# A change to a kernel

A Trainium2 kernel in raw Bass. Each change is traced through the code before it is run; then its result is given, and at the end why.

## The inputs

From the reference program:

~~~python
kernel_name = 'mk_adaln_d1_jaxref_r8_2b9e6b'
~~~

The reference program's inputs, by name, type and shape:

~~~text
L0_attn_x: float32 [16, 512, 128]
L0_attn_ln_g: float32 [128]
L0_attn_ln_b: float32 [128]
L0_attn_Wq: float32 [128, 1024]
L0_attn_Wk: float32 [128, 1024]
L0_attn_Wv: float32 [128, 1024]
L0_attn_Wo: float32 [1024, 128]
L0_ffn_w_gate: float32 [352, 128]
L0_ffn_w_up: float32 [352, 128]
L0_ffn_w_down: float32 [128, 352]
L0_c: float32 [16, 128]
L0_wmod: float32 [128, 768]
~~~

## The kernel

This version passes the check below. Parts that the changes do not touch are left out, as marked.

~~~python
from contextlib import ExitStack
import numpy as np
import concourse.bass as bass
from concourse import mybir
F32 = mybir.dt.float32
I32 = mybir.dt.int32
ALU = mybir.AluOpType
ACT = mybir.ActivationFunctionType
AX_X = mybir.AxisListType.X
P = 128
B = 16
NC = 4
D = 128
H = 16
HP = H // 2
DH = 64
R = 8
# ... lines 18 to 22 left out
SCALE = 0.125
# ... lines 24 to 30 left out
GB_N = 4
G = B // GB_N
T = GB_N * NC
HB = 32
# ... lines 35 to 40 stand in the diff
    eng.sem_inc(passed, 1)
class Chain:
    def __init__(self, eng, sem):
        self.eng, self.sem, self.n, self.base = eng, sem, 0, 0
# ... lines 45 to 48 left out
    def wait(self, n=None):
        self.eng.wait_ge(self.sem, self.base + (self.n if n is None else n))
# ... lines 51 to 53 left out
def make_identity(nc, pool, ident, sem, count, value=1.0):
# ... lines 55 to 58 left out
def bcast(ap, dim, n):
    a = ap.unsqueeze(dim)
    shape = list(a.shape)
    shape[dim] = n
    return a.to_broadcast(shape)
def token_stats(nc, ch, x, raw, mv, done, passed):
    for t in range(NC):
        ch.inc(nc.vector.bn_stats(raw[:, t], x[:, t]))
    wait_apart(ch.eng, ch.sem, ch.base + ch.n, passed)
    for t in range(NC):
        last = nc.vector.bn_aggr(mv[:, t], raw[:, t:t + 1])
    last.then_inc(done, 1)
# ... lines 71 to 74 left out
class HiddenInput:
# ... lines 76 to 79 left out
        at = 0
# ... lines 81 to 95 left out
        at = slice(n * GB_N, (n + 1) * GB_N)
# ... lines 97 to 104 left out
    def vector(self, dve, ch, k, i, passed):
        V, x, md = self.nc.vector, self.x[i], self.md[i]
# ... lines 107 to 118 left out
def front_pass(nc, x, ln_g, ln_b, c, wmod, s_mod, s_c, s_xnt, s_base):
    with ExitStack() as ctx:
        sb = lambda name, shape, dt=F32: ctx.enter_context(nc.sbuf_tensor("f_" + name, shape, dt))
        ps = lambda name, shape: ctx.enter_context(nc.psum_tensor("f_" + name, shape, F32))
        sem = lambda name: ctx.enter_context(nc.semaphore("f_" + name))
        S = 4
# ... lines 125 to 143 left out
        x_in, md_in, saved = ([sem(f"{n}{s}") for s in range(S)] for n in ("x_in", "md_in", "saved"))
        stat_ok, rstd_ok, nm_ok, hat_ok, pool_chain = (
            [sem(f"{n}{k}") for k in range(2)] for n in ("stat_ok", "rstd_ok", "nm_ok", "hat_ok", "pool_chain"))
        nhalf_ok, dve_chain, passed = sem("nhalf_ok"), sem("dve_chain"), sem("passed")
# ... lines 148 to 159 left out
        with nc.Block() as block:
            @block.sync
            def _(sp):
# ... lines 163 to 166 left out
                def store(b, s):
                    sp.wait_ge(evac_ok, b + 1)
                    sp.dma_start(s_xnt[b], xt[s][:]).then_inc(saved[s], 16)
                    sp.dma_start(s_c[b], cm[s][:]).then_inc(saved[s], 16)
                    sp.dma_start(s_base[b], bs[s][:]).then_inc(saved[s], 16)
# ... lines 172 to 193 left out
                for s in range(S):
                    sp.wait_ge(saved[s], STORES * (B // S + 1))
            @block.gpsimd
            def _(pool):
# ... lines 198 to 200 left out
                def rsqrt(b, s, k):
                    wait_apart(pool, stat_ok[k], b + 1, passed)
# ... lines 203 to 213 left out
            def _(act):
# ... lines 215 to 227 left out
                def evacuate(b, s, i):
                    act.wait_ge(saved[s], (b - s) * (STORES // S) + STORES)
# ... lines 230 to 246 left out
            def _(pe):
# ... lines 248 to 273 left out
            def _(dve):
# ... lines 275 to 293 left out
                def make_xn(b, s, product):
                    dve.wait_ge(hat_ok[1], b + 1)
                    scaled = ch.inc(nc.vector.tensor_tensor(ns[s][:], ns[s][:], bcast(lng[:], 1, NC), ALU.mult))
# ... lines 297 to 338 left out
def fp4_blocks(nc, ch, jobs):
    last = {}
    def each(instruction, first=False):
# ... lines 342 to 345 left out
    V = nc.vector
# ... lines 347 to 354 left out
    for k, (v, amax, scale, inv, step, done) in enumerate(jobs):
        ch.wait(last[k])
        V.tensor_tensor(v, v, bcast(scale, 2, QB), ALU.mult).then_inc(done, 1)
# ... lines 358 to 379 left out
def ffn_pass(nc, s_wgu, s_wdn, s_mod, s_x1, s_h, out):
    with ExitStack() as ctx:
        sb = lambda name, shape, dt=F32: ctx.enter_context(nc.sbuf_tensor("m_" + name, shape, dt))
        ps = lambda name, shape: ctx.enter_context(nc.psum_tensor("m_" + name, shape, F32))
        sem = lambda name: ctx.enter_context(nc.semaphore("m_" + name))
# ... lines 385 to 390 left out
        S = 4
# ... lines 392 to 408 left out
        p_y = ps("py", [P, NC, D])
        ident_ok, w_dma, w_turned, w_ok = (sem(n) for n in ("ident_ok", "w_dma", "w_turned", "w_ok"))
        x_in = [sem(f"x_in{s}") for s in range(S)]
        saved = [sem(f"saved{s}") for s in range(2)]
        nhalf_ok, dve_chain, passed = (sem(n) for n in ("nhalf_ok", "dve_chain", "passed"))
# ... lines 414 to 426 left out
        with nc.Block() as block:
            @block.sync
            def _(sp):
# ... lines 430 to 433 left out
                def store(b, s):
                    sp.wait_ge(y_ok, b + 1)
                    sp.dma_start(out[b].rearrange("(c p) d -> p c d", p=P), ys[s % 2][:]).then_inc(saved[s % 2], 16)
# ... lines 437 to 453 left out
                for s in range(2):
                    sp.wait_ge(saved[s], 16 * (B // 2 + 1))
            @block.gpsimd
            def _(pool):
# ... lines 458 to 462 left out
            def _(act):
# ... lines 464 to 472 left out
                def turned(b, s):
                    for k, (at, n) in enumerate(FI_CHUNKS):
                        act.wait_ge(hht_mm, b * NW + (k + 1))
                        nc.scalar.activation(hht[s % 2][0:n, k], p_hht[(NW * s + k) % 2][0:n], ACT.Copy).then_inc(hht_ok, 1)
# ... lines 477 to 491 left out
            def _(pe):
# ... lines 493 to 537 left out
            def _(dve):
                ch = Chain(dve, dve_chain)
                for s in range(2):
                    dve.sem_inc(saved[s], 16)
                def finish(b, s):
                    dve.wait_ge(y_mm, b + 1)
                    dve.wait_ge(saved[s % 2], (b - s % 2) * 8 + 16)
                    ch.link(nc.vector.tensor_tensor(ys[s % 2][:], p_y[:], gb[s][:].to_broadcast([P, NC, D]), ALU.mult))
                    nc.vector.tensor_tensor(ys[s % 2][:], ys[s % 2][:], xs[s][:], ALU.add).then_inc(y_ok, 1)
                def combine(b, s):
                    dve.wait_ge(up_ok, b * NC + NC)
                    nc.vector.tensor_tensor(hh[s % 2][:], sg[s % 2][:], up[s % 2][:], ALU.mult).then_inc(hh_ok, 1)
# ... lines 550 to 575 left out
NQ = T * HP
RING = 8
class Units:
    def __init__(self, eng, banks, filled, emptied, passed):
        self.eng, self.banks, self.filled, self.emptied, self.passed = eng, banks, filled, emptied, passed
        self.n, self.base = 0, 0
    def fill(self, k=1, apart=False):
        at = [self.banks[(self.n + i) % RING] for i in range(k)]
        self.n += k
        if not (isinstance(self.base, int) and self.n <= RING):
            if apart:
                wait_apart(self.eng, self.emptied, self.base + (self.n - RING), self.passed)
            else:
                self.eng.wait_ge(self.emptied, self.base + (self.n - RING))
        return at if k > 1 else at[0]
    def empty(self):
        bank = self.banks[self.n % RING]
# ... lines 593 to 598 stand in the diff
        if apart:
            wait_apart(self.eng, self.emptied, self.base + mark, self.passed)
        else:
            self.eng.wait_ge(self.emptied, self.base + mark)
def attention_pass(nc, Wq, Wk, Wv, Wo, w_gate, w_up, w_down, s_mod, s_c, s_xnt, s_base, s_x1, s_wgu, s_wdn, s_h):
    with ExitStack() as ctx:
        sb = lambda name, shape, dt=F32: ctx.enter_context(nc.sbuf_tensor("a_" + name, shape, dt))
        sem = lambda name: ctx.enter_context(nc.semaphore("a_" + name))
        ident, decay = sb("ident", [P, P]), sb("decay", [P, P])
        wk, wv = sb("wk", [P, H, DH]), sb("wv", [P, H, DH])
        wo = sb("wo", [P, HP, D])
        solve = sb("solve", [P, 2 * NQ * HB + 2 * HB])
        halves = solve[:, HB:HB + 2 * NQ * HB].rearrange("p (z q c) -> p z q c", z=2, c=HB)
        kept, gram = halves[:, 0], halves[:, 1]
# ... lines 613 to 621 stand in the diff
        wkt, wvt, wqt = (blocks[:, i].rearrange("p (h m) -> p h m", m=P) for i in (1, 3, 5))
        recip, root, half = sb("recip", [P, 2, HB]), sb("root", [P, 2, HB]), sb("half", [P, 2, HB])
        outer_all = sb("outer", [P, 4 * KEPT * HB])
        cg = [sb(f"cg{i}", [P, NC, D]) for i in range(2)]
        cc = sb("cc", [P, T, D])
        xa, xb, xc = (sb(n, [P, T, D]) for n in ("xa", "xb", "xc"))
# ... lines 628 to 631 left out
        fp4_tmp = [w_tmp[:, FI * i:FI * i + FI] for i in range(3)]
        fp4_tmp = [w_tmp[:, 3 * FI + NBI * i:3 * FI + NBI * i + NBI] for i in range(3)] + fp4_tmp
# ... lines 634 to 642 stand in the diff
        ident_ok, w_in, consts_ok = sem("ident_ok"), sem("w_in"), sem("consts_ok")
        filled, emptied, units_ok = sem("filled"), sem("emptied"), sem("units_ok")
        cg_in, cg_used = [sem(f"cg_in{i}") for i in range(2)], sem("cg_used")
        cc_in, cc_used = sem("cc_in"), sem("cc_used")
        lead_in, lead_out = sem("lead_in"), sem("lead_out")
# ... lines 648 to 654 stand in the diff
        free, kept_free = (x.rearrange("p q c -> p (q c)") for x in (gram, kept))
        n_x, n_md = GB_N * NC * D, GB_N * 2 * D
# ... lines 657 to 663 left out
        def rows(s, half):
            return slice(s * DH, s * DH + DH) if half is None else slice(s * DH + half * HB, s * DH + half * HB + HB)
        def beside(first, second):
# ... lines 667 to 673 stand in the diff
                self.pe.wait_ge(w_in, 16 * 4)
                for w in (wk, wv, None):
# ... lines 676 to 682 left out
            def gram_stage(self, g):
                def load_and_scale(tp):
                    bb = tp // 2
                    if tp % 2 == 0:
                        self.pe.wait_ge(cg_in[bb % 2], (g * 2 + (bb // 2 + 1)) * 16)
                    for i in range(2):
                        for half in range(2):
                            bank = self.u.fill()
                            last = nc.tensor.matmul(bank[:], cg[bb % 2][:, 2 * (tp % 2) + i], wk[:, 8 * half:8 * half + 8, :].rearrange("p h d -> p (h d)"),
                                                    start=True, stop=True)
                            self.done(last)
# ... lines 694 to 699 stand in the diff
                            for s in range(2):
                                h = 2 * (4 * half + i) + s
                                last = nc.tensor.matmul(bank[rows(s, None), i * P:(i + 1) * P].rearrange("p (t c) -> p t c", t=2), wk[:, h, :],
# ... lines 703 to 718 stand in the diff
            def kept_free(self):
                self.u.need(self.u.mark())
                self.pe.sem_inc(kept_read, 1)
            def to_problems(self, src, mark):
                self.u.need(mark)
                for jb in range(HB // 4):
                    bank = self.u.fill()
# ... lines 726 to 731 stand in the diff
                    bank = self.u.fill()
                    for i in range(4):
# ... lines 734 to 740 stand in the diff
                self.at["lead"] = self.u.mark()
            def scale_rows(self, k, stationary, moving):
# ... lines 743 to 749 left out
                last.then_inc(filled, 2)
                return self.u.mark()
            def squares(self, k, half, mask, known):
# ... lines 753 to 763 left out
                last.then_inc(filled, 4)
                return self.u.mark()
            def schur(self, g):
# ... lines 767 to 772 left out
                for k in range(NQ // 32):
                    if k + 1 < NQ // 32:
# ... lines 775 to 781 stand in the diff
                self.at["sback"] = self.u.mark()
            def assemble(self, g):
# ... lines 784 to 793 left out
            def moments(self, src, mark):
                if mark is not None:
                    self.u.need(mark)
                for tb in range(T // 4):
                    bank = self.u.fill()
                    for i in range(4):
# ... lines 800 to 806 stand in the diff
                    bank = self.u.fill()
                    for i in range(4):
                        for s in range(2):
                            h = 2 * (4 * half + i) + s
# ... lines 811 to 817 stand in the diff
                    two = self.u.fill(2)
                    for b in range(2):
                        for i in range(4):
                            hp = 4 * k + i
                            last = nc.tensor.matmul(two[b][:, i * P:(i + 1) * P].rearrange("p (t r) -> p t r", r=R), w[rows(b, None), hp, :],
# ... lines 823 to 829 stand in the diff
                    two = self.u.fill(2, apart=True)
                    for i in range(8):
                        for c in range(4):
                            for s in range(2):
                                q = 32 * k + 8 * c + i
                                last = nc.tensor.matmul(two[s][32 * c:32 * c + R, i * DH:(i + 1) * DH], src[rows(s, None), q, :],
                                                        pair[rows(s, None), q, :], start=True, stop=True)
# ... lines 837 to 886 stand in the diff
                        bank = self.u.fill()
# ... lines 888 to 894 stand in the diff
                    if c:
                        nc.tensor.matmul(bank[:].rearrange("p (b d) -> p b d", d=D), decay[:],
                                         xb[:].rearrange("p (b c) d -> p b c d", c=NC)[:, :, c - 1],
                                         start=True, stop=False, skip_group_check=True)
                    for bb in range(GB_N):
                        t = NC * bb + c
                        last = nc.tensor.matmul(bank[:, bb * P:(bb + 1) * P], xc[:, t], xa[:, t], start=(c == 0), stop=True,
# ... lines 902 to 920 stand in the diff
                pass
            def move(self, out, view, scale=1.0):
                nc.scalar.activation(out, view, ACT.Copy, scale=scale).then_inc(emptied, 1)
            def flag(self, sem_):
                self.act.wait_ge(emptied, self.u.base + self.u.n)
                self.act.sem_inc(sem_, 1)
# ... lines 927 to 931 left out
            def gram_stage(self, g):
                def ck_units(tp):
                    for i in range(2):
                        for half in range(2):
                            bank = self.u.empty()
                            self.move(ck[tp % 2][:, i, BANK * half:BANK * half + BANK], bank[:])
                def g_units(tp):
                    for half in range(2):
                        bank = self.u.empty()
                        of = lambda x: x.rearrange("p (t h) c -> p h t c", h=HP)[:, 4 * half:4 * half + 4, 2 * tp:2 * tp + 2]
                        columns = bank[:].rearrange("p (h t c) -> p h t c", t=2, c=DH)
# ... lines 943 to 964 stand in the diff
                for s in range(2):
                    bank = self.u.empty()
# ... lines 967 to 972 left out
            def solved(self, dst, scale=1.0):
                self.scale_rows(0)
                for k in range(NQ // 32):
                    if k + 1 < NQ // 32:
                        self.scale_rows(k + 1)
# ... lines 978 to 984 stand in the diff
                self.solved(pair[:].rearrange("p q (z c) -> p q z c", z=2))
            def tiles(self, dst):
# ... lines 987 to 1082 stand in the diff
            def _(sp):
                sp.dma_start(wk[:], Wk.rearrange("k (h d) -> k h d", h=H)).then_inc(w_in, 16)
                sp.dma_start(wv[:], Wv.rearrange("k (h d) -> k h d", h=H)).then_inc(w_in, 16)
                sp.dma_start(xa[:, 0:HP, :], Wq.rearrange("k (h d) -> k h d", h=HP)).then_inc(w_in, 16)
                sp.dma_start(wo[:], Wo.rearrange("(h p) n -> p h n", p=P)).then_inc(w_in, 16)
                def load_c(g, which):
                    for bb in which:
                        sp.wait_ge(cg_used, g * GB_N + bb + 1)
                        sp.dma_start(cg[bb % 2][:], s_c[g * GB_N + bb]).then_inc(cg_in[bb % 2], 16)
                def load_cc(g):
                    sp.wait_ge(cc_used, g + 1)
# ... lines 1094 to 1101 stand in the diff
                        sp.dma_start(base_in[:], s_base[b]).then_inc(base_ok, 16)
# ... lines 1103 to 1114 stand in the diff
                load_c(0, range(2))
                for w, (buf, at, n) in zip((w_gate,) * NW + (w_up,) * NW, ffn_w):
                    sp.dma_start(buf[0:n], w[at:at + n, :]).then_inc(ffn_w_in, 16)
                sp.dma_start(ffn_wd, w_down).then_inc(ffn_w_in, 16)
                load_c(0, range(2, GB_N))
                load_c(1, range(2))
                load_cc(0)
                sp.wait_ge(ffn_w_ok, 1)
# ... lines 1123 to 1138 stand in the diff
                for n in range(G - 1):
                    hidden.store(sp, n, n % 2, n + 1, s_h)
                    if n + 2 < G - 1:
# ... lines 1142 to 1144 left out
                sp.wait_ge(hidden.stored, 16 * (G - 1))
                sp.wait_ge(saved, 16 * B + 16 * GB_N)
                sp.wait_ge(ffn_w_saved, 16 * (2 * NW + 1))
            @block.gpsimd
            def _(pool):
# ... lines 1150 to 1152 left out
                pool.sem_inc(consts_ok, 1)
                nc.gpsimd.memset(nhalf[:], -0.5).then_inc(nhalf_ok, 1)
                pool.wait_ge(nhalf_ok, 1)
                nc.gpsimd.memset(half[:], 0.5).then_inc(nhalf_ok, 1)
                pool.wait_ge(nhalf_ok, 2)
                def roots(n):
                    for i, (a, b) in enumerate(ROOTS):
                        pool.wait_ge(pivots_ok, n * 3 + (i - 2))
                        nc.gpsimd.tensor_tensor(root[:, :, a:b], recip[:, :, a:b], half[:, :, a:b], ALU.pow).then_inc(roots_ok, 1)
                def combine(g):
                    for bb in range(GB_N):
                        b, y = g * GB_N + bb, xc[:, NC * bb:NC * bb + NC]
                        pool.wait_ge(y_out, b + 1)
                        pool.wait_ge(base_ok, b * 32 + 32)
# ... lines 1167 to 1180 stand in the diff
                run(act, Scalar(act))
            @block.tensor
            def _(pe):
                pe.wait_ge(consts_ok, 1)
                run(pe, Tensor(pe))
            @block.vector
            def _(dve):
# ... lines 1188 to 1194 stand in the diff
                def factor(block_, n, done):
                    m = by_columns(block_)
# ... lines 1197 to 1229 left out
                    inverse = pivot(0, settled)
                    for j in range(HB):
                        end = KEPT if j < KEPT else HB
                        ch.wait(inverse)
                        if j + 1 in (ROOTS[0][1], ROOTS[1][1]):
                            dve.sem_inc(pivots_ok, 1)
# ... lines 1236 to 1252 left out
                        if j + 1 < KEPT:
                            inverse = pivot(j + 1, settled)
                            add(j, "left", left)
                            add(j, "right", right)
                        elif j + 1 == KEPT:
                            settled = add(j, "right", right)
                            add(j, "left", left)
                            inverse = pivot(j + 1, settled)
                        elif j + 1 < HB:
                            settled = add(j, "near", near)
                            add(j, "left", left)
                            inverse = pivot(j + 1, settled)
                    ch.wait(inverse)
                    dve.sem_inc(pivots_ok, 1)
# ... lines 1267 to 1270 left out
                    V.tensor_tensor(m[:, :, KEPT:HB, KEPT:HB], m[:, :, KEPT:HB, KEPT:HB], bcast(root[:, :, KEPT:HB], 2, KEPT), ALU.mult).then_inc(done, 1)
                def lead(g):
                    dve.wait_ge(lead_in, g + 1)
                    factor(lead_blocks, g * 2 + 1, lead_out)
                def schur(g):
                    dve.wait_ge(schur_in, g + 1)
                    factor(schur_blocks, g * 2 + 2, schur_out)
                def orthogonalise(g):
                    dve.wait_ge(basis_in, g + 1)
                    for k in range(R):
                        u = basis[:, k]
                        sq = prod[:, 0:2 * DH].rearrange("p (s d) -> p s d", s=2)
                        ch.link(V.tensor_tensor(sq, u, u, ALU.mult))
# ... lines 1284 to 1289 stand in the diff
                            pr = prod[:, 0:n * 2 * DH].rearrange("p (n s d) -> p n s d", s=2, d=DH)
                            ch.link(V.tensor_tensor(wvec[:], u, bcast(dinv[:, :, k], 2, DH), ALU.mult))
                            ch.link(V.tensor_tensor(pr.rearrange("p n s d -> p n (s d)"), rest.rearrange("p n s d -> p n (s d)"),
                                                    bcast(wvec[:].rearrange("p s d -> p (s d)"), 1, n), ALU.mult))
                            ch.link(V.tensor_reduce(dots[:, 0:n], pr, op=ALU.add, axis=AX_X))
                            for s in range(2):
# ... lines 1296 to 1305 stand in the diff
                ch.link(last)
                dve.wait_ge(ident_ok, 2)
# ... lines 1308 to 1321 left out
                dve.sem_inc(ffn_w_ok, 1)
# ... lines 1323 to 1335 left out
def build(nc, x, ln_g, ln_b, Wq, Wk, Wv, Wo, w_gate, w_up, w_down, c, wmod, out):
    scratch = lambda name, shape: nc.dram_tensor(name, shape, F32).ap()
    s_mod = scratch("s_mod", (B, NMOD, D))
    s_c, s_xnt, s_base, s_x1 = (scratch(n, (B, P, NC, D)) for n in ("s_c", "s_xnt", "s_base", "s_x1"))
# ... lines 1340 to 1346 left out
def kernel(**inputs):
# ... lines 1348 to 1351 left out
    for name in _INS:
        a = np.ascontiguousarray(inputs[name])
        arrays[f"in_{name}"] = a
        args.append(nc.dram_tensor(f"in_{name}", a.shape, mybir.dt.from_np(a.dtype), kind="ExternalInput").ap())
# ... lines 1356 to 1359 left out
~~~

## The check

Each version is built for the chip and then run in the instruction-level simulator with its race detector on. The run must end, and the outputs must be finite and agree with the reference within bounds. A version can fail by a data race, a semaphore race, a deadlock, NaN or inf, wrong values, a read of memory that it has not written, or a refusal by the build. The simulator fills memory that was never written with NaN and refuses most reads of bytes that still belong to an earlier tile.

## Change 1, to the kernel above

~~~diff
--- before.py
+++ after.py
@@ -35,6 +35,7 @@
 KEPT = 16
 FACTOR_LINKS = 9 * HB + 6
 ROOTS = ((0, 16), (16, 28), (28, HB))
+LENGTHS = ((0, 6), (6, R))
 BANK = 512
 def wait_apart(eng, sem, count, passed):
     eng.wait_ge(sem, count)
@@ -593,6 +594,8 @@
         self.n += 1
         self.eng.wait_ge(self.filled, self.base + self.n)
         return bank
+    def skip(self, k):
+        self.n += k
     def mark(self):
         return self.n
     def need(self, mark, apart=False):
@@ -613,9 +616,9 @@
         eyes = [solve[:, 0:HB], solve[:, HB + 2 * NQ * HB:2 * HB + 2 * NQ * HB]]
         work, pair = sb("work", [P, NQ, HB]), sb("pair", [P, NQ, DH])
         scaled = sb("scaled", [P, NQ // 2, DH])
-        leads = pair[:, NQ // 2:NQ, :].rearrange("p q (z c) -> p (q z) c", z=2)
+        leads = scaled[:].rearrange("p q (z c) -> p (q z) c", z=2)
         minus = [sb(f"minus{h}", [P, P]) for h in range(2)]
-        ck = [pair[:, 32 * i:32 * i + 32, :].rearrange("p (t h) c -> p t (h c)", t=2) for i in range(2)]
+        ck = [work[:, NQ // 2 * i:NQ // 2 * (i + 1), :].rearrange("p (t h) c -> p t (h c)", t=2) for i in range(2)]
         blocks = sb("blocks", [P, 7, HB * HB])
         by_columns = lambda x: x.rearrange("p b (c r) -> p b c r", r=HB)
         lead_blocks, schur_blocks = blocks[:, 0:3:2], blocks[:, 4:7:2]
@@ -634,9 +637,9 @@
         ya, yb = (sb(n, [P, NQ, R]) for n in ("ya", "yb"))
         basis = sb("basis", [P, R, 2, DH])
         norm, dinv, dots = sb("norm", [P, 2]), sb("dinv", [P, 2, R]), sb("dots", [P, R, 2])
-        wvec = sb("wvec", [P, 2, DH])
+        wvec, length = sb("wvec", [P, 2, DH]), sb("length", [P, 2, R])
         prod = outer_all
-        xnt = [sb(f"xnt{i}", [P, NC, D]) for i in range(2)]
+        xnt = [sb(f"xnt{i}", [P, NC, D]) for i in range(GB_N)]
         base_in, ga = sb("base_in", [P, NC, D]), sb("ga", [P, 1, D])
         nhalf = sb("nhalf", [P, GB_N, NC])
         banks = [ctx.enter_context(nc.psum_tensor(f"a_bank{i}", [P, BANK], F32)) for i in range(RING)]
@@ -648,7 +651,8 @@
         pivots_ok, roots_ok = sem("pivots_ok"), sem("roots_ok")
         schur_in, schur_out = sem("schur_in"), sem("schur_out")
         basis_in, basis_out = sem("basis_in"), sem("basis_out")
-        xnt_in, xnt_used = [sem(f"xnt_in{i}") for i in range(2)], sem("xnt_used")
+        xnt_in, xnt_used = [sem(f"xnt_in{i}") for i in range(GB_N)], sem("xnt_used")
+        norms_ok, lengths_ok = sem("norms_ok"), sem("lengths_ok")
         base_ok, y_out, x1_ok, saved = sem("base_ok"), sem("y_out"), sem("x1_ok"), sem("saved")
         ffn_w_in, ffn_w_ok, ffn_w_saved = sem("ffn_w_in"), sem("ffn_w_ok"), sem("ffn_w_saved")
         pool_chain, dve_chain, passed = sem("pool_chain"), sem("dve_chain"), sem("passed")
@@ -667,7 +671,7 @@
             return bass.AP(first.tensor, first.offset, [first.ap[0], [second.offset - first.offset, 2], first.ap[1]])
         class Tensor:
             def __init__(self, pe):
-                self.pe, self.u, self.at = pe, Units(pe, banks, filled, emptied, passed), {}
+                self.pe, self.u, self.at, self.order = pe, Units(pe, banks, filled, emptied, passed), {}, []
             def done(self, last):
                 last.then_inc(filled, 1)
             def weights(self):
@@ -694,6 +698,8 @@
                     self.at["ck", tp] = self.u.mark()
                 def project(tp):
                     self.u.need(self.at["ck", tp])
+                    if tp % 2 == 1:
+                        self.pe.sem_inc(cg_used, 1)
                     for half in range(2):
                         bank = self.u.fill()
                         for i in range(4):
@@ -703,16 +709,14 @@
                                                         ck[tp % 2][:, :, h * DH:(h + 1) * DH], start=True, stop=True)
                         self.done(last)
                 load_and_scale(0)
+                yield
                 for tp in range(T // 2):
                     if tp + 1 < T // 2:
                         load_and_scale(tp + 1)
-                        if (tp + 1) % 2 == 1:
-                            self.cg_used()
+                        yield
                     project(tp)
+                    yield
                 self.at["gram"] = self.u.mark()
-            def cg_used(self):
-                self.u.need(self.u.mark())
-                self.pe.sem_inc(cg_used, 1)
             def grams_read(self):
                 self.u.need(self.u.mark())
                 self.pe.sem_inc(gram_free, 1)
@@ -726,6 +730,8 @@
                     for i in range(4):
                         last = nc.tensor.transpose(bank[:, i * P:(i + 1) * P], src[:, :, 4 * jb + i], ident[:])
                     self.done(last)
+                    if jb % 2 == 1:
+                        yield
             def from_problems(self, first):
                 rows_ = blocks[:, first:first + 4].rearrange("p b (c r) -> p (b c) r", r=HB)
                 for rb in range(HB // 4):
@@ -734,7 +740,7 @@
                         last = nc.tensor.transpose(bank[:, i * P:(i + 1) * P], rows_[:, :, 4 * rb + i], ident[:])
                     self.done(last)
             def lead_extract(self, g):
-                self.to_problems(leads, self.at["gram"])
+                yield from self.to_problems(leads, self.at["gram"])
             def lead_return(self, g):
                 self.pe.wait_ge(lead_out, g + 1)
                 self.from_problems(0)
@@ -775,7 +781,7 @@
                         marks.append(scale(k + 1))
                     self.u.need(marks[k], apart=True)
                     m = self.squares(k, 1, minus[1], gram)
-                self.to_problems(gram, m)
+                straight(self.to_problems(gram, m))
             def schur_return(self, g):
                 self.pe.wait_ge(schur_out, g + 1)
                 self.from_problems(3)
@@ -800,7 +806,10 @@
                         t = 4 * tb + i
                         last = nc.tensor.matmul(bank[:, i * P:(i + 1) * P], cc[:, t], src(t), start=True, stop=True)
                     self.done(last)
-                return self.u.mark()
+                    mark = self.u.mark()
+                    if tb % 2 == 1:
+                        yield
+                return mark
             def down_to_heads(self, w, src, mark):
                 self.u.need(mark)
                 for half in range(2):
@@ -811,7 +820,9 @@
                             last = nc.tensor.matmul(bank[rows(s, None), i * P:(i + 1) * P].rearrange("p (t r) -> p t r", r=R), w[:, h, :],
                                                     src[:, :, h * R:(h + 1) * R], start=True, stop=True)
                     self.done(last)
-                return self.u.mark()
+                mark = self.u.mark()
+                yield
+                return mark
             def up_to_model(self, w, src, mark):
                 self.u.need(mark)
                 for k in range(2):
@@ -823,7 +834,9 @@
                                                     src[rows(b, None)].rearrange("p (t h) r -> p t h r", h=HP)[:, :, hp, :],
                                                     start=True, stop=True)
                         self.done(last)
-                return self.u.mark()
+                    mark = self.u.mark()
+                yield
+                return mark
             def apply_inverse(self, src, mark, via):
                 self.u.need(mark, apart=True)
                 def products(k):
@@ -837,50 +850,51 @@
                     last.then_inc(filled, 2)
                     return self.u.mark()
                 marks = [products(0)]
+                yield
                 for k in range(NQ // 32):
                     if k + 1 < NQ // 32:
                         marks.append(products(k + 1))
+                        yield
                     self.u.need(marks[k])
                     for half in range(2):
                         bank = self.u.fill()
                         for i in range(4):
                             last = nc.tensor.transpose(bank[:, i * P:(i + 1) * P], via[:, 8 * (k % 2) + 4 * half + i], ident[:])
                         self.done(last)
-                return self.u.mark()
+                    mark = self.u.mark()
+                yield
+                return mark
             def subspace(self, g):
                 self.pe.wait_ge(cc_in, (g + 1) * 16 * GB_N)
-                m = self.moments(lambda t: wv[:, :, 0:R], None)
-                m = self.down_to_heads(wk, xa, m)
-                m = self.apply_inverse(ya, m, xb)
-                m = self.up_to_model(wvt, yb, m)
-                m = self.moments(lambda t: xa[:, t], m)
-                m = self.down_to_heads(wk, xb, m)
-                m = self.apply_inverse(ya, m, xa)
+                m = yield from self.moments(lambda t: wv[:, :, 0:R], None)
+                m = yield from self.down_to_heads(wk, xa, m)
+                m = yield from self.apply_inverse(ya, m, xb)
+                m = yield from self.up_to_model(wvt, yb, m)
+                m = yield from self.moments(lambda t: xa[:, t], m)
+                m = yield from self.down_to_heads(wk, xb, m)
+                m = yield from self.apply_inverse(ya, m, xa)
                 self.u.need(m)
-                self.turn(lambda r: yb[:, :, r])
+                yield from self.turn(lambda r: yb[:, :, r])
             def turn(self, src):
                 for rb in range(R // 4):
                     bank = self.u.fill()
                     for i in range(4):
                         last = nc.tensor.transpose(bank[:, i * P:(i + 1) * P], src(4 * rb + i), ident[:])
                     self.done(last)
-                return self.u.mark()
+                mark = self.u.mark()
+                yield
+                return mark
             def output(self, g):
-                self.pe.wait_ge(basis_out, 2 * g + 1)
-                vec = lambda r: basis[:, r].rearrange("p s d -> p (s d)")
-                mu = self.turn(vec)
-                self.u.need(mu)
-                self.pe.sem_inc(basis_used, 1)
-                self.pe.wait_ge(basis_out, 2 * g + 2)
-                mz = self.turn(vec)
-                mp = self.up_to_model(wqt, ya, mu)
-                m = self.apply_inverse(yb, mz, xb)
-                m = self.up_to_model(wkt, ya, m)
-                m = self.moments(lambda t: xa[:, t], m)
+                self.pe.wait_ge(basis_out, g + 1)
+                mz = yield from self.turn(lambda r: basis[:, r].rearrange("p s d -> p (s d)"))
+                mp = yield from self.up_to_model(wqt, yb, mz)
+                m = yield from self.apply_inverse(yb, mz, xb)
+                m = yield from self.up_to_model(wkt, ya, m)
+                m = yield from self.moments(lambda t: xa[:, t], m)
                 self.u.need(m)
                 self.pe.sem_inc(cc_used, 1)
-                m = self.down_to_heads(wv, xb, m)
-                m = self.up_to_model(wo, yb, m)
+                m = yield from self.down_to_heads(wv, xb, m)
+                m = yield from self.up_to_model(wo, yb, m)
                 for buf, mark in ((xc, mp), (xa, m)):
                     self.u.need(mark)
                     for tb in range(T // 4):
@@ -888,7 +902,9 @@
                         for i in range(4):
                             last = nc.tensor.transpose(bank[:, i * P:(i + 1) * P], buf[:, 4 * tb + i], ident[:])
                         self.done(last)
-                m = self.u.mark()
+                        m = self.u.mark()
+                        if tb % 2 == 1:
+                            yield
                 for c in range(NC):
                     self.u.need(m)
                     bank = self.u.fill()
@@ -902,19 +918,20 @@
                                                 skip_group_check=True)
                     self.done(last)
                     m = self.u.mark()
+                    yield
                 self.u.need(m)
                 for bb in range(GB_N):
-                    self.pe.wait_ge(xnt_in[bb % 2], (g * 2 + (bb // 2 + 1)) * 16)
-                    bank = self.u.fill()
+                    self.pe.wait_ge(xnt_in[bb], (g + 1) * 16)
+                    spare = SPARE if bb == GB_N - 1 else 0
+                    bank = self.u.fill(1 + spare)
+                    bank = bank[0] if spare else bank
                     for c in range(NC):
-                        last = nc.tensor.matmul(bank[:, c * P:(c + 1) * P], xnt[bb % 2][:, c], xb[:, NC * bb + c], start=True, stop=True)
-                    self.done(last)
-                    if bb % 2 == 1:
-                        self.u.need(self.u.mark())
-                        self.pe.sem_inc(xnt_used, 2)
+                        last = nc.tensor.matmul(bank[:, c * P:(c + 1) * P], xnt[bb][:, c], xb[:, NC * bb + c], start=True, stop=True)
+                    last.then_inc(filled, 1 + spare)
+                    yield
         class Scalar:
             def __init__(self, act):
-                self.act, self.u = act, Units(act, banks, filled, emptied, passed)
+                self.act, self.u, self.order = act, Units(act, banks, filled, emptied, passed), []
             def grams_read(self):
                 pass
             def kept_free(self):
@@ -943,22 +960,28 @@
                         nc.scalar.activation(of(leads), columns[:, :, :, 0:HB], ACT.Copy)
                         self.move(of(gram), columns[:, :, :, HB:DH])
                 ck_units(0)
+                yield
                 for tp in range(T // 2):
                     if tp + 1 < T // 2:
                         ck_units(tp + 1)
+                        yield
                     g_units(tp)
+                    yield
             def to_problems(self, block_, h, done):
                 for jb in range(HB // 4):
                     bank = self.u.empty()
                     self.move(by_columns(block_)[:, :, 4 * jb:4 * jb + 4, :].rearrange("p s j i -> p j s i"),
                               bank[:].rearrange("p (j s h i) -> p j s h i", j=4, s=2, h=2)[:, :, :, h])
-                self.flag(done)
+                    if jb == HB // 4 - 1:
+                        self.flag(done)
+                    if jb % 2 == 1:
+                        yield
             def from_problems(self, dst):
                 for jb in range(HB // 4):
                     bank = self.u.empty()
                     self.move(dst[:, :, 4 * jb:4 * jb + 4], bank[:].rearrange("p (j q) -> p q j", j=4))
             def lead_extract(self, g):
-                self.to_problems(lead_blocks, 0, lead_in)
+                yield from self.to_problems(lead_blocks, 0, lead_in)
             def lead_return(self, g):
                 self.from_problems(work)
             def scale_rows(self, k):
@@ -978,7 +1001,7 @@
                     self.squares(k, dst, scale)
             def schur(self, g):
                 self.solved(halves.rearrange("p z q c -> p q z c"), -1.0)
-                self.to_problems(schur_blocks, 1, schur_in)
+                straight(self.to_problems(schur_blocks, 1, schur_in))
             def schur_return(self, g):
                 self.from_problems(work)
             def assemble(self, g):
@@ -987,96 +1010,135 @@
                 for tb in range(T // 4):
                     bank = self.u.empty()
                     self.move(dst[:, 4 * tb:4 * tb + 4], bank[:].rearrange("p (t d) -> p t d", d=D))
+                    if tb % 2 == 1:
+                        yield
             def heads(self, dst):
                 for half in range(2):
                     bank = self.u.empty()
                     self.move(dst[:].rearrange("p (t h) r -> p h t r", h=HP)[:, 4 * half:4 * half + 4], bank[:].rearrange("p (h t r) -> p h t r", h=4, r=R))
+                yield
             def model(self, dst, scale=1.0):
                 for k in range(2):
                     for b in range(2):
                         bank = self.u.empty()
                         self.move(dst[:].rearrange("p t (h s r) -> p s h t r", s=2, r=R)[:, b, 4 * k:4 * k + 4],
                                   bank[:].rearrange("p (h t r) -> p h t r", h=4, r=R), scale)
+                    yield
             def inverse(self, dst, via):
                 def products(k):
                     for s in range(2):
                         bank = self.u.empty()
                         self.move(via[:, 8 * (k % 2):8 * (k % 2) + 8, s * DH:(s + 1) * DH], bank[:].rearrange("p (i d) -> p i d", d=DH))
                 products(0)
+                yield
                 for k in range(NQ // 32):
                     if k + 1 < NQ // 32:
                         products(k + 1)
+                        yield
                     for half in range(2):
                         bank = self.u.empty()
                         self.move(dst[:, 32 * k:32 * k + 32].rearrange("p (c i) r -> p i c r", c=4)[:, 4 * half:4 * half + 4],
                                   bank[:].rearrange("p (i c z) -> p i c z", i=4, c=4)[:, :, :, 0:R])
+                    yield
             def turned(self, dst):
                 for rb in range(R // 4):
                     bank = self.u.empty()
                     self.move(dst[:, :, 4 * rb:4 * rb + 4], bank[:].rearrange("p (r q) -> p q r", r=4))
+                yield
             def subspace(self, g):
                 self.act.wait_ge(ffn_w_saved, 16 * (2 * NW + 1))
-                self.tiles(xa)
-                self.heads(ya)
-                self.inverse(yb, xb)
-                self.model(xa)
-                self.tiles(xb)
-                self.heads(ya)
-                self.inverse(yb, xa)
+                yield from self.tiles(xa)
+                yield from self.heads(ya)
+                yield from self.inverse(yb, xb)
+                yield from self.model(xa)
+                yield from self.tiles(xb)
+                yield from self.heads(ya)
+                yield from self.inverse(yb, xa)
                 for rb in range(R // 4):
                     bank = self.u.empty()
                     self.move(basis[:, 4 * rb:4 * rb + 4].rearrange("p r s d -> p r (s d)"), bank[:].rearrange("p (r c) -> p r c", r=4))
                 self.flag(basis_in)
+                yield
             def output(self, g):
-                self.turned(ya)
-                self.turned(yb)
+                yield from self.turned(yb)
                 self.act.wait_ge(saved, g * 16 * GB_N + 16 * GB_N)
-                self.model(xc, SCALE)
-                self.inverse(ya, xb)
-                self.model(xa)
-                self.tiles(xb)
-                self.heads(yb)
-                self.model(xa)
-                self.tiles(xc)
-                self.tiles(xa)
+                yield from self.model(xc, SCALE)
+                yield from self.inverse(ya, xb)
+                yield from self.model(xa)
+                yield from self.tiles(xb)
+                yield from self.heads(yb)
+                yield from self.model(xa)
+                yield from self.tiles(xc)
+                yield from self.tiles(xa)
                 for c in range(NC):
                     bank = self.u.empty()
                     self.move(xb[:].rearrange("p (b c) d -> p b c d", c=NC)[:, :, c], bank[:].rearrange("p (b d) -> p b d", d=D))
+                    yield
                 for bb in range(GB_N):
                     bank = self.u.empty()
                     self.move(xc[:, NC * bb:NC * bb + NC], bank[:].rearrange("p (c d) -> p c d", d=D))
                     self.flag(y_out)
-        basis_used = sem("basis_used")
-        def walk(e, g, last):
-            if not last:
-                e.gram_stage(g + 1)
-                e.lead_extract(g + 1)
+                    self.act.sem_inc(xnt_used, 1)
+                    if bb == GB_N - 1:
+                        self.u.skip(SPARE)
+                        self.act.sem_inc(emptied, SPARE)
+                    yield
+        def straight(steps):
+            for _ in steps:
+                pass
+        def woven(e, *parts):
+            done = [0] * len(parts)
+            live = list(range(len(parts)))
+            while live:
+                i = min(live, key=lambda k: (done[k] / parts[k][1], k))
+                at = e.u.n
+                try:
+                    next(parts[i][0])
+                except StopIteration:
+                    live.remove(i)
+                done[i] += e.u.n - at
+            e.order.append(tuple(done))
+        def feed(e, g):
+            yield from e.gram_stage(g)
+            yield from e.lead_extract(g)
+        def walk(e, g, ahead):
             e.schur_return(g)
             e.assemble(g)
-            if last:
+            if ahead < 0:
                 e.kept_free()
-            e.subspace(g)
-            if not last:
+            straight(e.subspace(g))
+            if ahead >= 0:
                 e.lead_return(g + 1)
                 e.schur(g + 1)
-            e.output(g)
+            if ahead > 0:
+                woven(e, (e.output(g), OUTPUT_UNITS), (feed(e, g + 2), FEED_UNITS))
+                assert e.order[-1] == (OUTPUT_UNITS + SPARE, FEED_UNITS)
+            else:
+                straight(e.output(g))
         def run(eng, e):
             e.weights()
-            e.gram_stage(0)
-            e.lead_extract(0)
+            straight(feed(e, 0))
             e.lead_return(0)
             e.schur(0)
+            straight(feed(e, 1))
             start = e.u.n
-            with eng.Fori(0, G - 1) as g:
+            with eng.Fori(0, G - 2) as g:
                 e.u.base = g * UNITS
-                walk(e, g, False)
+                walk(e, g, 1)
             assert e.u.n - start == UNITS and UNITS % RING == 0
-            e.u.base = (G - 1) * UNITS
+            e.u.base = (G - 2) * UNITS
             e.u.n = start
+            walk(e, G - 2, 0)
             e.grams_read()
-            walk(e, G - 1, True)
-        UNITS = (3 * T + 4 * (HB // 4) + 2 * (NQ // 8) + 16 * (NQ // 32)
-                 + 3 * (T // 4) + 3 * 2 + 4 * 4 + 3 * (R // 4) + 2 * (T // 4) + NC + GB_N)
+            walk(e, G - 1, -1)
+        APPLY_UNITS = 4 * (NQ // 32)
+        FEED_UNITS = 3 * T + HB // 4
+        OUTPUT_UNITS = R // 4 + 3 * 4 + APPLY_UNITS + 3 * (T // 4) + 2 + NC + GB_N
+        SUBSPACE_UNITS = 2 * (T // 4) + 2 * 2 + 2 * APPLY_UNITS + 4 + R // 4
+        SOLVE_UNITS = 2 * (NQ // 32) + NQ // 8 + HB // 4
+        UNITS = FEED_UNITS + OUTPUT_UNITS + SUBSPACE_UNITS + 2 * SOLVE_UNITS + HB // 4
+        SPARE = -UNITS % RING
+        UNITS += SPARE
         LINKS = 2 * FACTOR_LINKS + 4 * R + 6 * (R - 1)
         with nc.Block() as block:
             @block.sync
@@ -1094,8 +1156,6 @@
                     for bb in range(GB_N):
                         sp.dma_start(cc[:, NC * bb:NC * bb + NC], s_c[g * GB_N + bb]).then_inc(cc_in, 16)
                 def tail(g):
-                    for bb in range(2):
-                        load_xnt(g, bb)
                     for bb in range(GB_N):
                         b = g * GB_N + bb
                         sp.wait_ge(x1_ok, b + 1)
@@ -1103,12 +1163,11 @@
                         sp.dma_start(ga[:], s_mod[b, GA:GA + 1, :].partition_broadcast(P)).then_inc(base_ok, 16)
                         if bb >= 1:
                             store(g, bb - 1)
-                        if bb + 2 < GB_N:
-                            load_xnt(g, bb + 2)
                     store(g, GB_N - 1)
-                def load_xnt(g, bb):
-                    sp.wait_ge(xnt_used, g * GB_N + bb + 1)
-                    sp.dma_start(xnt[bb % 2][:], s_xnt[g * GB_N + bb]).then_inc(xnt_in[bb % 2], 16)
+                def load_xnt(g):
+                    for bb in range(GB_N):
+                        sp.wait_ge(xnt_used, g * GB_N + bb + 1)
+                        sp.dma_start(xnt[bb][:], s_xnt[g * GB_N + bb]).then_inc(xnt_in[bb], 16)
                 def store(g, bb):
                     sp.wait_ge(x1_ok, g * GB_N + bb + 2)
                     sp.dma_start(s_x1[g * GB_N + bb], xc[:, NC * bb:NC * bb + NC]).then_inc(saved, 16)
@@ -1123,16 +1182,18 @@
                 for i, (buf, at, n) in enumerate(ffn_w):
                     sp.dma_start(s_wgu[i // NW, at:at + n, :], buf[0:n]).then_inc(ffn_w_saved, 16)
                 sp.dma_start(s_wdn, ffn_wd).then_inc(ffn_w_saved, 16)
+                load_c(1, range(2, GB_N))
                 with sp.Fori(0, G - 2) as g:
-                    load_c(g + 1, range(2, GB_N))
                     load_c(g + 2, range(2))
+                    load_xnt(g)
+                    load_c(g + 2, range(2, GB_N))
+                    load_cc(g + 1)
                     tail(g)
-                    load_cc(g + 1)
-                load_c(G - 1, range(2, GB_N))
+                load_xnt(G - 2)
+                load_cc(G - 1)
                 tail(G - 2)
-                load_cc(G - 1)
+                load_xnt(G - 1)
                 sp.wait_ge(gram_free, 1)
-                sp.wait_ge(saved, 16 * GB_N * G)
                 hidden.load(sp, 0, 0, s_x1, s_mod)
                 sp.wait_ge(kept_read, 1)
                 hidden.load(sp, 1, 1, s_x1, s_mod)
@@ -1167,14 +1228,20 @@
                         nc.gpsimd.tensor_tensor(y, y, ga[:].to_broadcast([P, NC, D]), ALU.mult).then_inc(pool_chain, 1)
                         pool.wait_ge(pool_chain, b + 1)
                         nc.gpsimd.tensor_tensor(y, y, base_in[:], ALU.add).then_inc(x1_ok, 1)
+                def lengths(g):
+                    for i, (a, b) in enumerate(LENGTHS):
+                        pool.wait_ge(norms_ok, g * 2 + (i + 1))
+                        nc.gpsimd.tensor_tensor(length[:, :, a:b], dinv[:, :, a:b], half[:, :, a:b], ALU.pow).then_inc(lengths_ok, 1)
                 roots(1)
+                roots(2)
                 with pool.Fori(0, G - 1) as g:
-                    roots(g * 2 + 2)
                     roots(g * 2 + 3)
+                    lengths(g)
+                    roots(g * 2 + 4)
                     combine(g)
-                roots(2 * G)
                 for n in range(G - 1):
                     hidden.pool(pool, n)
+                lengths(G - 1)
                 combine(G - 1)
             @block.scalar
             def _(act):
@@ -1188,7 +1255,7 @@
                 ch = Chain(dve, dve_chain)
                 V = nc.vector
                 dve.sem_inc(x1_ok, 1)
-                dve.sem_inc(xnt_used, 2)
+                dve.sem_inc(xnt_used, GB_N)
                 dve.sem_inc(saved, 16 * GB_N)
                 dve.sem_inc(cg_used, 2)
                 dve.sem_inc(cc_used, 1)
@@ -1284,6 +1351,8 @@
                         ch.link(V.tensor_reduce(norm[:], sq, op=ALU.add, axis=AX_X))
                         ch.link(V.tensor_scalar(norm[:], norm[:], 1e-30, None, ALU.max))
                         ch.link(V.reciprocal(dinv[:, :, k], norm[:]))
+                        if k + 1 in (LENGTHS[0][1], LENGTHS[1][1]):
+                            dve.sem_inc(norms_ok, 1)
                         n = R - 1 - k
                         if n:
                             rest = basis[:, k + 1:]
@@ -1296,10 +1365,9 @@
                                 ch.inc(V.tensor_tensor(pr[:, :, s], bcast(dots[:, 0:n, s], 2, DH), bcast(u[:, s], 1, n), ALU.mult))
                             ch.wait()
                             ch.link(V.tensor_tensor(rest, rest, pr, ALU.subtract))
-                    dve.sem_inc(basis_out, 1)
-                    dve.wait_ge(basis_used, g + 1)
+                    dve.wait_ge(lengths_ok, g * 2 + 2)
                     for s in range(2):
-                        last = V.tensor_tensor(basis[:, :, s], basis[:, :, s], bcast(dinv[:, s], 2, DH), ALU.mult)
+                        last = V.tensor_tensor(basis[:, :, s], basis[:, :, s], bcast(length[:, s], 2, DH), ALU.mult)
                     last.then_inc(basis_out, 1)
                 for tile in minus:
                     last = V.memset(tile[:], 0.0)
~~~

### Trace

1. Hunks in order.
- `LENGTHS` is added: splits (0,6) and (6,8) of R.
- `Units.skip(k)` is added: it advances `n` without a wait.
- `leads` moves from `pair` to `scaled`; `ck` moves from `pair` to halves of `work`.
- `length` is added and `xnt` goes from 2 to 4 buffers; new semaphores `norms_ok`, `lengths_ok`, and four `xnt_in`.
- `Tensor` methods become generators; `cg_used` is incremented inside `project`; `basis_used` is removed, and `output` does one turn instead of two.
- The last xnt unit takes `1 + SPARE` banks.
- `Scalar` methods become generators with yields of their own; `xnt_used` is now raised by it.
- `straight`, `woven`, `feed`, a new `walk`/`run`, and new unit constants.
- The sync load order changes; gpsimd gains `lengths`; vector raises `norms_ok` and multiplies by `length`.

2. Unit constants. T=16, NQ=128, HB=32, R=8. `FEED_UNITS` = 48+8 = 56. `APPLY_UNITS` = 16. `OUTPUT_UNITS` = 2+12+16+12+2+4+4 = 52. `SUBSPACE_UNITS` = 8+4+32+4+2 = 50. `SOLVE_UNITS` = 8+16+8 = 32. The sum is 56+52+50+64+8 = 230, `SPARE` = 2, and `UNITS` = 232, a multiple of 8. The old total was 232 with one more turn of 2 units, so 230 agrees.

3. Does the spare pair unbalance the ring? Tensor does `fill(3)` and `last.then_inc(filled, 3)`. Scalar empties 1, flags `y_out`, then `skip(SPARE)` and `sem_inc(emptied, SPARE)`. Both sides advance by 3, and `flag` has waited for its own move first, so the increments come in order. This closes.

4. Gpsimd `lengths`: it waits for `norms_ok` at 2g+1 and then 2g+2; vector raises it at k=5 and k=7 after a linked `reciprocal`. `dinv[:, :, 0:6]` is written by then. `half` is memset over all HB columns before `nhalf_ok` 2. Vector waits for `lengths_ok` at 2g+2 before the multiply. `length` is written before it is read.

5. Removal of `basis_used`: only one `basis_out` is now raised per group, and `output` waits for g+1. `output` then reads only the final `basis`. Closed.

6. `woven` picks the next part from unit counts: `i = min(live, key=lambda k: (done[k] / parts[k][1], k))`. Tensor and Scalar each run it separately. Banks are handed over only by number, so unit n must mean the same thing on both sides. Question: do the yields fall after the same numbers of units? The assertion compares only the final totals, `(OUTPUT_UNITS + SPARE, FEED_UNITS)` = (54, 56), which any order meets.

7. Yields compared.
- `gram_stage`: both 4, then 4,2 in turn, then a final 2. Same.
- `to_problems`, `moments`/`tiles`, `down_to_heads`/`heads`, `turn`/`turned`: same.
- Tensor `up_to_model` has `mark` inside the k loop but `yield` after it: one step of 4 units. Scalar `model` has `yield` inside `for k`: two steps of 2.
- Tensor `apply_inverse` yields after the products, and only once after the loop: 2, 2, 4, 4, 4. Scalar `inverse` yields after each pair of halves too: eight steps of 2.

These differ, so the schedules must be run by hand.

8. The output part is chosen when 14·O <= 13·F. Tensor, with units numbered from the weave's start:
- O: turn 0-1. F: ck0 2-5 (O=2, F=4).
- 28 <= 52: O: model of `wqt`, 6-9 (O=6).
- 84 > 52: F: ck1 10-13 (F=8).
- O: products0 14-15; F: g0 16-17; O: products1 18-19; F: ck2 20-23 (O=10, F=14).
- O: halves0 24-25 and products2 26-27; F: g1 28-29 (F=16).
- 196 <= 208: O: halves1 30-31 and products3 32-33 (O=18).
- 252 > 208: F: ck3 34-37 (F=20).
- 252 <= 260: O: halves2 and halves3 are next in order.

9. Step 8's last line needs its unit numbers: in `apply_inverse`, halves2 belongs to trip k=2 and runs after the yield of products3, without a further yield until after halves3. So units 38-39 are halves2 and 40-41 are halves3.

Scalar:
- Turn 0-1; ck0 2-5; model k=0 6-7 (O=4).
- 56 > 52: ck1 8-11 (F=8).
- Model k=1 12-13, products0 14-15, g0 16-17, products1 18-19, ck2 20-23, halves0 24-25, products2 26-27, g1 28-29, halves1 30-31 (O=16).
- 224 > 208: ck3 32-35 (F=20).
- 224 <= 260: products3 36-37.

10. Effect at units 8-13. Tensor fills 8-9 with model k=1 and 10-13 with ck1. Scalar copies 8-11 to `ck[1]` and 12-13 to `xc`. So `ck[1]` takes up-projection data and half of `xc` takes half of a scaled c. All these banks are filled over 512 columns, so no unwritten bytes are read; the numbers are finite but wrong. `xc` is read by Tensor much later, when its `fill` waits (n−8) have already taken `emptied` past unit 13, so this place alone is not a race.

11. Effect at units 32-37. Tensor's products3 sits in units 32-33, and `marks[3]` is 34. Scalar puts those banks in `ck[1]`, and writes `via[:, 8:16]` (that is `xb`) only at units 36-37, after `filled` 37 and 38. Tensor for k=3 does `self.u.need(marks[k])`, which needs `emptied` >= 34, then transposes `via[:, 8 * (k % 2) + ...]`, slots 8-15, into units 40-41. Can something else order the writes first? `fill` for units 40 and 41 asks for `emptied` >= 33 and 34 only (n−8). halves2 needs `marks[2]` = 28. Nothing asks for 37 or 38 before those transposes.

Thus the ScalarE write of `xb` slots 8-15 at units 36-37 and the TensorE reads of the same bytes have no order between them. The Trainium skill's overview says engines run in parallel and synchronize only through semaphores, and that unsynced access to one memory is a real hazard.

12. Deadlock question: both sides use 110 units in the weave, and PE's needs are all at marks already filled by PE. Scalar waits only on `filled` in unit order, plus `saved`. The counts reach their targets whatever view is used, so a hang is not indicated.

13. Other places, briefly. `load_xnt` has one buffer per bb and waits on `xnt_used`, seeded with 4 and raised after each `y_out` flag, so reuse closes. `cg_used` now follows the need on `ck`, whose emptying implies that the reads of `cg` finished. The aliasing of `scaled` and `work` with the feed depends partly on lines left out.

14. Weighing. The units disagree in the first woven trip. The missing order on `xb` occurs there on every schedule and a race detector meets it during the run; the wrong contents of `ck[1]` and `xc` would appear at the latest when outputs are compared. The forecast is a data race, with wrong values as the second choice.

Verdict before the run: it fails with a data race (chance of passing: 3 in 100).

### Result

The version failed with a data race.

~~~text
RaceCondition: Single-core race (core 0)
WRITE(a_xb) without proper synchronization with prior op READ(a_xb) which is PE instruction #3300, but this WRITE is only synchronized with PE instructions through #3290.
Prior Instruction I-7260 :  PE Matmult wait:S[a_emptied]>=R[PE_tmp_7257] out=[dt.float32@a_bank0_set:[[512, 128], [1, 128]]] in=[dt.float32@a_ident_set:[[128, 128], [1, 128]], dt.float32@a_xb_set+1024:[[2048, 128], [1, 128]]] start_tensor_calc=True stop_tensor_calc=True is_transpose=True tile_size=(128, 128) tile_position=(0, 0) 
Current Instruction I-2474 : ACT Activation wait:S[a_filled]>=R[Activation_tmp_2471] out=[dt.float32@a_xb_set+1024:[[2048, 128], [128, 8], [1, 64]]] in=[dt.float32@a_bank4_set:[[512, 128], [1, 512]], 0, 1, 0] func=ActivationFunctionType.Copy  update:S[a_emptied]++1
~~~

## Trying a fix

Steps 7 and 11 found it. ACT's write `a_xb_set+1024` from `a_bank4_set` is unit 36; PE's transpose into `a_bank0_set` is unit 40. Units 37 to 39 hold PE #3291 to #3299, hence #3300 against #3290. Tensor's two late yields must enter their `k` loops.

~~~diff
--- before.py
+++ after.py
@@ -836,5 +836,5 @@
                         self.done(last)
                     mark = self.u.mark()
-                yield
+                    yield
                 return mark
             def apply_inverse(self, src, mark, via):
@@ -863,5 +863,5 @@
                         self.done(last)
                     mark = self.u.mark()
-                yield
+                    yield
                 return mark
             def subspace(self, g):
~~~

`up_to_model` now steps by 2 and 2 like `model`, and `apply_inverse` by eight twos like `inverse`, so `woven` makes the same choices on both engines. Every other pair of yields already agrees. The totals stay 54 and 56, and the returned marks still cover the last `k`. No buffer or semaphore is added. What remains is a second fault hidden by the first, in the aliases of `work` and `scaled` or in left-out lines; nothing printed points to one. Chance of passing: 93 in 100.

The patched version passed the check.

The run confirms that with both `yield` lines inside `for k` the kernel passes the simulator's check; the patched version was not run on a chip. The patch cures the fault and keeps the weave, with no wait added. Neither hunk was run alone, so the `up_to_model` hunk's separate share is not proven. The "must" above is too strict: giving `model` and `inverse` the coarser yields that Tensor had would also make the steps equal, though that was not run. The assertion on `e.order[-1]` still compares totals alone, and is a place to strengthen.

## Why change 1 failed

Unit n is `banks[n % RING]` on both sides, but it carries the same work only if PE and ACT order their steps alike. `woven` chooses from unit counts, so equal steps between yields give equal choices on both engines, and unequal steps can give different orders, as they did here. Before the change both engines walked one fixed sequence, which gave this. The rule of equal numbering comes from the code. A chip would be harmed too: PE could read `xb` before ACT's write, and banks would go to wrong buffers.

The trace in hindsight. The forecast was right. Steps 7 to 11 decided it: the yields were compared and both numberings run. Step 12 is false in "Scalar waits only on `filled` in unit order, plus `saved`": `flag` also waits on `emptied`. Step 10's second fault, mixed `ck[1]` and `xc` contents, was not shown by the run: those copies come earlier, at units 8-13, but the run stopped at the race before any output was compared. The patched version lacks it, since the `up_to_model` hunk aligns those steps. Step 13's doubt over `scaled` and `work` rested on left-out lines; the patched version shows no simulator fault there.

To carry over. When two engines each interleave generators by unit counts and hand banks over by number, compare the units between yields on both sides; an assertion on final totals does not show equal order.
